# A change to a kernel

A Trainium2 kernel in raw Bass for eight cores. Each change is traced through the code before it is run; then its result is given, and at the end why.

## The inputs

From the reference program:

~~~python
kernel_name = 'mk_sandwich_d1_jaxref_2048_fbd073'
def setup_inputs(seed: int = 0):
    np.random.seed(seed)
    _w = jnp.asarray
    def _L0_attn_setup():
        import jax, jax.numpy as jnp
        import numpy as np
        D_INNER = 2048
        D_STATE = 16
        key = jax.random.key(seed)
        k1, k2 = jax.random.split(key)
        B, L = (4, 2048)
        x = jax.random.normal(k1, (B, L, D_INNER), dtype=jnp.float32)
        A_init = jnp.arange(1, D_STATE + 1, dtype=jnp.float32)
        A_log = jnp.log(jnp.broadcast_to(A_init[None, :], (D_INNER, D_STATE)))
        D = jnp.ones((D_INNER,), dtype=jnp.float32)
        fan_in = D_INNER
        bound = 1.0 / np.sqrt(fan_in)
        W_xproj = jax.random.uniform(k2, (D_INNER + 2 * D_STATE, D_INNER), minval=-bound, maxval=bound, dtype=jnp.float32)
        return {'x': x, 'A_log': A_log, 'D': D, 'W_xproj': W_xproj}
    _L0_attn_in = _L0_attn_setup()
    def _L0_ffn_setup():
        import jax, jax.numpy as jnp
        import numpy as np
        EPS_LN = 1e-05
        EPS_ACT = 1e-05
        EPS_W = 1e-08
        def _layer_norm(x):
            mu = jnp.mean(x, axis=-1, keepdims=True)
            xc = x - mu
            var = jnp.mean(xc * xc, axis=-1, keepdims=True)
            return xc * jax.lax.rsqrt(var + EPS_LN)
        def _activation_quant(x):
            scale = 127.0 / jnp.clip(jnp.max(jnp.abs(x), axis=-1, keepdims=True), EPS_ACT)
            return jnp.clip(jnp.round(x * scale), -128, 127) / scale
        def _weight_quant(w):
            scale = jnp.clip(jnp.mean(jnp.abs(w)), EPS_W)
            return jnp.clip(jnp.round(w / scale), -1, 1) * scale
        def _bitlinear(x, w, b):
            xn = _layer_norm(x)
            xq = _activation_quant(xn)
            wq = _weight_quant(w)
            return jnp.einsum('bsd,fd->bsf', xq, wq) + b
        key = jax.random.key(seed)
        k1, k2, k3, k4, k5 = jax.random.split(key, 5)
        d_model, d_ff = (2048, 8192)
        B, S = (4, 2048)
        x = jax.random.normal(k1, (B, S, d_model), dtype=jnp.float32)
        lim1 = 1.0 / np.sqrt(d_model)
        lim2 = 1.0 / np.sqrt(d_ff)
        w1 = jax.random.uniform(k2, (d_ff, d_model), jnp.float32, -lim1, lim1)
        b1 = jax.random.uniform(k3, (d_ff,), jnp.float32, -lim1, lim1)
        w2 = jax.random.uniform(k4, (d_model, d_ff), jnp.float32, -lim2, lim2)
        b2 = jax.random.uniform(k5, (d_model,), jnp.float32, -lim2, lim2)
        return {'x': x, 'w1': w1, 'b1': b1, 'w2': w2, 'b2': b2}
    _L0_ffn_in = _L0_ffn_setup()
    _d = {
        "L0_attn_x": _L0_attn_in["x"],
        "L0_attn_A_log": _L0_attn_in["A_log"],
        "L0_attn_D": _L0_attn_in["D"],
        "L0_attn_W_xproj": _L0_attn_in["W_xproj"],
        "L0_ffn_w1": _L0_ffn_in["w1"],
        "L0_ffn_b1": _L0_ffn_in["b1"],
        "L0_ffn_w2": _L0_ffn_in["w2"],
        "L0_ffn_b2": _L0_ffn_in["b2"],
    }
    _x0 = _d["L0_attn_x"]
    _d["L0_attn_x"] = jax.random.normal(jax.random.fold_in(jax.random.key(seed), 1), (8, 2048, 2048), dtype=_x0.dtype)
    del _x0
    return _d
~~~

## The kernel

This version passes the check below. Parts that the changes do not touch are left out, as marked.

~~~python
import contextlib
import numpy as np
import concourse.bass as bass
import concourse.mybir as mybir
from concourse.bass_utils import run_bass_kernel_spmd
F32 = mybir.dt.float32
BF16 = mybir.dt.bfloat16
FP8 = mybir.dt.float8e4
AF = mybir.ActivationFunctionType
ALU = mybir.AluOpType
AX = mybir.AxisListType
T = 2048
D = 2048
NST = 16
FF = 8192
TC = 256
NCH = T // TC
NTB = T // 128
ND = D // 128
NK = NCH * ND
# ... lines 21 to 28 left out
NPE = 4
NPC = 6
NGU = (NST - NPE) // 2
# ... lines 32 to 49 left out
def build_nc():
# ... lines 51 to 56 left out
    app_h = dram("app", [128, ND * NST], kind="ExternalInput")
# ... lines 58 to 68 left out
    bc_h = dram("bc_s", [NCH, 2 * NST * TC])
# ... lines 70 to 91 left out
    epsc = sb("epsc", 128, 1)
# ... lines 93 to 105 left out
    eps2c = sb("eps2c", 128, 1)
    base = place["at"]
    ps = [nc.alloc_psum_tensor(f"pb{i}", [128, 512], F32)[:, :] for i in range(8)]
    tbank = [ps[6].bitcast(BF16), ps[7].bitcast(BF16)]
# ... lines 110 to 112 left out
    wxt = [sb(f"wxt{i}", 128, ND * 128) for i in range(2)]
    xlt = [xlt0, sb("xlt1", 128, ND * TC)]
    bbf = sb("bbf", 128, (NST - NPE) * TC)
    diag = sb("diag", 128, 2 * NPE * 128)
    place["at"] = max(place["at"], xq1_at + NTB * D * 2)
    h0_at = place["at"]
    hbf0 = sb("hbf0", 128, NST * TC)
    c_at = place["at"]
    cbf = sb("cbf", 128, NST * TC)
    u_at = place["at"]
    ub = sb("ub", 128, (NST - NPE) * TC)
    asb = [sb(f"asb{i}", 128, 2 * TC) for i in range(NPE // 2)]
# ... lines 125 to 127 left out
    dtb = [sb(f"dtb{i}", 128, TC) for i in range(2)]
    h1_at = place["at"]
    hbf = [hbf0, sb("hbf1", 128, NST * TC)]
# ... lines 131 to 135 left out
    dxt = [sb(f"dxt{i}", 128, TC) for i in range(2)]
    dxx = [sb(f"dxx{i}", 128, TC) for i in range(2)]
    wxbc = sb("wxbcT", 128, ND * 32)
    app = sb("appT", 128, ND * NST)
    hst = sb("hst", 128, ND * NST)
    ws_at = place["at"]
    ws = [sb(f"wsl{i}", 128, WS) for i in range(2)]
    wq = [sb(f"wq{i}", 128, WS, FP8) for i in range(2)]
    dxq = [sb(f"dxq{i}", 128, TC) for i in range(2)]
    bcb = sb("bcb", 32, TC)
    ysd = sb("ysd", 128, TC)
# ... lines 147 to 156 stand in the diff
    w1s = [sbat(f"w1s{i}", 128, ND * 512, FP8, w1_at[i]) for i in range(3)]
    gp = [sbat(f"gp{i}", 128, 1024, F32, ws_at + 8192 + 4096 * i) for i in range(3)]
    xq2 = [sbat(f"xq2_{i}", 128, 1024, BF16, u_at + 8192 + 2048 * i) for i in range(2)]
    wqs = [sbat(f"wqs{i}", 128, W2S, FP8, u_at + 8192 + W2S * i) for i in range(4)]
    b1b = [sbat(f"b1b{i}", 128, 512, F32, sp_at + 2048 * i) for i in range(2)]
    hb = [sbat(f"hb{i}", 128, 512, F32, c_at + 2048 * i) for i in range(3)]
    gb = [sbat(f"gb{i}", 128, 512, F32, c_at + 6144 + 2048 * i) for i in range(4)]
    gbn = sbat("gbn", 128, NTB * NFS * 6, F32, ws_at)
    gmx = sbat("gmx", 128, NTB * NFS, F32, ws_at + 6144)
# ... lines 166 to 195 left out
    s_me = sem("misc_ev")
    s_wxl = [sem(f"wxt_in{i}") for i in range(2)]
    s_xp = sem("xproj")
    s_ab = sem("sp_abs")
    s_se = sem("sp_exp")
    s_sp = sem("sp_ln")
    s_dt = sem("dt_out")
# ... lines 203 to 206 left out
    s_cl = [sem(f"c_in{i}") for i in range(2)]
    s_a = sem("a_exp")
    s_u = sem("u_out")
    s_uq = sem("u_pe")
    s_dT = sem("dx_tr")
    s_de = sem("dx_tr_ev")
# ... lines 213 to 215 left out
    s_hc = sem("hc_out")
    s_hp = sem("h_end_pool")
    s_hcp = sem("hc_out_pool")
# ... lines 219 to 253 left out
    order = [("x", 0, g) for g in range(8)] + [("bc", 0), ("bt", 0)]
    for c in range(NCH):
        if c == 2:
            order.append(("w", 0))
        if c >= 1:
            order += [("q", 2 * c - 2, h) for h in range(2)]
            order += [("q", 2 * c - 1, h) for h in range(2)]
        if c + 1 < NCH:
            order += [("x", c + 1, g) for g in range(8)] + [("bc", c + 1), ("bt", c + 1)]
# ... lines 263 to 268 stand in the diff
    slices += [("round", 0, i) for i in range(NW)] + [("sum", 1, i) for i in range(4, NW)]
    first_of = {}
    at = 0
    for k in range(NK):
# ... lines 273 to 278 stand in the diff
        return w2_h[i // 16, :, (i % 16) * WS:(i % 16 + 1) * WS]
    nmr_order = [("x", 0)]
    for c in range(NCH):
        if c >= 1:
            nmr_order.append(("y", c - 1))
        if c + 1 < NCH:
            nmr_order.append(("x", c + 1))
    nmr_order.append(("y", NCH - 1))
    nmr_at = {key: i + 1 for i, key in enumerate(nmr_order)}
    late = (NTB - 2, NTB - 1)
    ff = [(fs, tb) for fs in range(2) for tb in range(NTB - 2)]
    ff += [(fs, tb) for fs in range(2) for tb in late]
# ... lines 291 to 304 left out
    def sp_wxt(e, k):
        if k >= 2:
            e.wait_ge(s_xp, k - 1)
        e.dma_start(out=wxt[k % 2], in_=wxpt_h[k % ND, :, :]).then_inc(s_wxl[k % 2], 16)
# ... lines 309 to 312 left out
    def sp_bc_store(e, c):
        evicted(e, ("bc", c))
        e.dma_start(out=bc_h[c, :].rearrange("(n t) -> n t", n=32),
                    in_=bcb[0:32, :]).then_inc(s_bcs, 16)
    def sp_b_loads(e, c):
        e.wait_ge(s_bcs, 16 * (c + 1))
        for g in range(NGU):
            if c >= 1:
                e.wait_ge(s_u, NGU * (c * ND - 1) + g + 1)
            at = (NPE + 2 * g) * TC
# ... lines 323 to 339 stand in the diff
    def sp_xq_store(e, tb):
        evicted(e, ("q", tb, 1))
        e.dma_start(out=xq1_h[tb, :, :], in_=xqs).then_inc(s_xst, 16)
    def sp_ssm(e):
        sp_tokens(e, 0)
        e.dma_start(out=wxbc, in_=wxbc_h[:, :]).then_inc(s_wxb, 16)
        sp_wxt(e, 0)
        sp_wxt(e, 1)
        sp_weight(e, 0)
# ... lines 349 to 362 stand in the diff
            if dh == 5 and c >= 1:
                sp_xq_store(e, 2 * c - 2)
            if dh == 5 and c + 1 < NCH:
                if c >= 1:
                    e.wait_ge(s_xq, 2 * c)
                else:
                    e.wait_ge(s_mt, misc[("x", 0, 7)] + 1)
                sp_tokens(e, c + 1)
            if dh == 6 and c >= 1:
                sp_xq_store(e, 2 * c - 1)
            if dh == 12:
                if c + 1 < NCH:
                    e.wait_ge(s_mt, misc[("x", c + 1, 7)] + 1)
                else:
                    e.wait_ge(s_xq, 2 * c)
                sp_tokens(e, c)
            for n in range(first_of[k], first_of[k + 1]):
                if slices[n][0] == "round":
                    sp_weight_store(e, n)
            for n in range(first_of[k] + 2, min(first_of[k + 1] + 2, first_of[NK])):
# ... lines 383 to 389 stand in the diff
                    in_=xq1_h[4 * q:4 * q + n, :, :].rearrange("b p d -> p b d")
                    ).then_inc(s_x1l[q], 16)
    def sp_w1(e, fs):
        e.dma_start(out=w1s[fs % 3], in_=wq1_h[fs, :, :]).then_inc(s_w1l[fs % 3], 16)
    def sp_b1(e, fs):
        e.dma_start(out=b1b[fs % 2], in_=b1_h[fs * 512:(fs + 1) * 512]
                    .partition_broadcast(128)).then_inc(s_b1[fs % 2], 16)
    def sp_first(e):
        e.wait_ge(s_xst, 16 * (NTB - 2))
        e.wait_ge(s_xp, NK)
        sp_xq1(e, 0, 4)
        sp_xq1(e, 1, 4)
        e.wait_ge(s_dtx, NK)
        e.wait_ge(s_dxx, NK)
        sp_xq1(e, 2, 4)
        e.wait_ge(s_u, NGU * NK)
# ... lines 406 to 408 left out
        e.wait_ge(s_ys, NK - 1)
        sp_w1(e, 1)
        sp_w1(e, 2)
        e.wait_ge(s_a, NST * NK)
        for fs in range(2):
            sp_b1(e, fs)
        e.wait_ge(s_sc, NST * NK)
# ... lines 416 to 442 left out
    def sp_ffn(e):
        for i, (fs, tb) in enumerate(ff):
# ... lines 445 to 447 left out
                if i == 8:
                    for t in late:
                        sp_r1_store(e, t)
                if i == 2 * NTB - 4:
                    e.wait_ge(s_wo, first_of[NK])
# ... lines 453 to 478 left out
        e.dma_start(out=b2b, in_=b2_h[:].partition_broadcast(128)).then_inc(s_b2, 16)
# ... lines 480 to 490 left out
    def rstd_of(e, k, lo, n, eps):
        e.wait_ge(s_var, k + 1)
        e.activation(out=lnv[:, lo:lo + n], in_=vag[:, 2 * lo + 1:2 * (lo + n):2], func=AF.Ln,
                     bias=eps[:, 0:1]).then_inc(s_lv, 1)
        e.wait_ge(s_lv, k + 1)
        e.activation(out=rpw[:, lo:lo + n], in_=lnv[:, lo:lo + n], func=AF.Exp,
                     scale=halfn[:, 0:1]).then_inc(s_pow, 1)
    def act_slice(e, n, step):
        kind, m, i = slices[n]
        if kind == "sum":
            e.wait_ge(s_wl[n % 2], 16 * (n // 2 + 1))
            e.activation(out=ws[n % 2], in_=ws[n % 2], func=AF.Abs,
                         accum_out=wsum[:, m * NW + i:m * NW + i + 1]).then_inc(s_wo, 1)
        elif step == 0:
            e.wait_ge(s_wl[n % 2], 16 * (n // 2 + 1))
            if i == 0:
                e.wait_ge(s_wi, 1)
            e.activation(out=ws[n % 2], in_=ws[n % 2], func=AF.Identity,
                         scale=winv[:, 0:1], bias=magp[:, 0:1]).then_inc(s_wv, 1)
        else:
            e.wait_ge(s_wv, i + 1)
            if i >= 2:
                e.wait_ge(s_wst[i % 2], 16 * (i // 2))
            e.activation(out=wq[i % 2], in_=ws[n % 2], func=AF.Sign, bias=magn[:, 0:1],
# ... lines 515 to 521 stand in the diff
            tt, q = divmod(g, 4)
            if c >= 2 and g == 0:
                e.wait_ge(s_dtx, ND * (c - 1))
                e.wait_ge(s_dxx, ND * (c - 1))
                e.wait_ge(s_xp, ND * (c - 1))
            dst = xlt[c % 2].rearrange("p (a t) -> p a t", t=TC)
            e.activation(out=dst[:, 4 * q:4 * q + 4, tt * 128:(tt + 1) * 128],
                         in_=src.rearrange("p (a t) -> p a t", t=128),
                         func=AF.Copy).then_inc(s_me, 1)
        elif key[0] == "bc":
            c = key[1]
            if c >= 1:
                e.wait_ge(s_bcs, 16 * c)
                e.wait_ge(s_mt, misc[("bt", c - 1)] + 1)
            e.activation(out=bcb[0:32, :], in_=src[0:32, 0:TC], func=AF.Copy).then_inc(s_me, 1)
        elif key[0] == "bt":
            c = key[1]
            if c >= 1:
                e.wait_ge(s_dg, c)
            e.activation(out=bts.rearrange("p (b n) -> p b n", b=2),
                         in_=src[:, 0:64].rearrange("p (b n) -> p b n", b=2)[:, :, 0:NPE],
                         func=AF.Copy).then_inc(s_me, 1)
        elif key[0] == "q":
            _, tb, h = key
            if h == 0 and tb >= 1 and tb not in late:
                e.wait_ge(s_xst, 16 * tb)
            if tb in late:
                dst = xq1t[:, tb * D + h * 1024:tb * D + (h + 1) * 1024]
            else:
                dst = xqs[:, h * 1024:(h + 1) * 1024]
            e.activation(out=dst, in_=src.bitcast(BF16), func=AF.Copy).then_inc(s_me, 1)
        else:
            m = key[1]
            e.activation(out=wtot[:, m:m + 1], in_=src[:, 0:1], func=AF.Copy).then_inc(s_me, 1)
# ... lines 556 to 562 stand in the diff
            dst = ysd.rearrange("p (t d) -> p t d", t=2)
        else:
            dst = ybf.rearrange("p (t d) -> p t d", t=2)[:, :, dh * 128:(dh + 1) * 128]
        e.activation(out=dst, in_=y_ps.rearrange("p (t d) -> p t d", t=2),
                     func=AF.Copy).then_inc(s_ye, 1)
    def act_y_first(e, c):
        e.wait_ge(s_r1, 2 * c)
        e.wait_ge(s_ye, ND * c + 1)
        e.activation(out=ybf.rearrange("p (t d) -> p t d", t=2)[:, :, 0:128],
                     in_=ysd.rearrange("p (t d) -> p t d", t=2), func=AF.Copy).then_inc(s_yc, 1)
    def act_softplus(e, k, step):
        sp_ = spt[k % 2]
        if step == 0:
# ... lines 576 to 582 stand in the diff
        else:
            e.wait_ge(s_se, k + 1)
            e.activation(out=sp_, in_=sp_, func=AF.Ln, bias=1.0).then_inc(s_sp, 1)
    def act_decay(e, k, n):
        g = 16 * k + n
        dh = k % ND
        if n == 0:
            e.wait_ge(s_dt, k + 1)
        if n < NPE:
            dst = asb[n // 2][:, (n % 2) * TC:(n % 2 + 1) * TC]
            if k >= 1 and n % 2 == 0:
                e.wait_ge(s_sc, g - 14)
        else:
            dst = a_ps[g % 8]
            if g >= 8 and n % 2 == 0:
                e.wait_ge(s_sc, g - 6)
        e.activation(out=dst, in_=dtb[k % 2], func=AF.Exp,
                     scale=app[:, dh * NST + n:dh * NST + n + 1]).then_inc(s_a, 1)
    def act_dx_evict(e, k):
# ... lines 602 to 608 stand in the diff
            e.wait_ge(s_ys, k - 1)
        e.activation(out=dxx[k % 2], in_=xlt[c % 2][:, dh * TC:(dh + 1) * TC],
                     func=AF.Identity, scale=dpp[:, dh:dh + 1]).then_inc(s_dxx, 1)
    def act_rest(e, k):
        c, dh = divmod(k, ND)
        if dh == 1 and c >= 1:
            act_norm_y(e, c - 1)
# ... lines 616 to 638 stand in the diff
            e.activation(out=tok[tt], in_=tok[tt], func=AF.Identity, scale=rpw[:, tt:tt + 1],
                         bias=nmr[:, tt:tt + 1]).then_inc(s_xap, 1)
    def act_round(e, tb):
        tk = tok[tb % 2]
        e.wait_ge(s_qa, tb + 1)
        e.activation(out=tk, in_=tk, func=AF.Identity, scale=sst[:, 5:6],
                     bias=magp[:, 0:1]).then_inc(s_qr, 1)
        if tb >= 1:
# ... lines 647 to 649 left out
    def act_ssm(e):
        kr = 0
        e.wait_ge(s_app, 16)
        e.activation(out=app, in_=app, func=AF.Exp).then_inc(s_ea, 1)
        e.wait_ge(s_const, 5)
        rstd_of(e, kr, 0, 2, epsc)
        kr += 1
        act_norm_x(e, 0)
        for g in range(8):
# ... lines 659 to 688 stand in the diff
            if k + 1 < NK:
                act_dxx(e, k + 1)
# ... lines 691 to 702 stand in the diff
        act_y(e, NK - 1)
        act_evict(e, ("w", 1))
        rstd_of(e, kr, 0, 2, epsc)
        act_norm_y(e, NCH - 1)
        return kr + 1
    def act_norm_y(e, c):
        e.wait_ge(s_nmr, nmr_at[("y", c)])
        for tt in range(2):
# ... lines 711 to 713 left out
    def act_v2(e, j):
# ... lines 715 to 718 left out
        if dq < 2:
            dst = w2s[dq][:, (j % 32) * W2S:(j % 32 + 1) * W2S]
        else:
            dst = wqs[j % 4]
# ... lines 723 to 725 left out
        e.activation(out=dst, in_=gp[j % 3], func=AF.Sign, bias=magn[:, 0:1],
                     saturate=False).then_inc(s_v2s, 1)
    def act_t2(e, tile, k):
# ... lines 729 to 738 left out
        e.activation(out=xq2t[tile % 2][:, k * 1024:(k + 1) * 1024], in_=tbank[g % 2],
                     func=AF.Copy).then_inc(s_x2e, 1)
    def act_ffn(e, kr):
        for i in range(NG1):
# ... lines 743 to 749 left out
            if i == 6:
                rstd_of(e, kr, 0, 2, eps2c)
                kr += 1
            if i == 12:
                act_round(e, late[0])
            if i == 17:
                act_evict(e, ("q", late[0], 0))
                act_evict(e, ("q", late[0], 1))
            if i == 18:
                act_round(e, late[1])
            if i == 24:
                act_evict(e, ("q", late[1], 0))
                act_evict(e, ("q", late[1], 1))
            if v2_at(i) is not None:
                act_v2(e, v2_at(i))
            if i - (NG1 - NTB) == 1:
                rstd_of(e, kr, 0, 1, epsc)
            if 4 <= i - (NG1 - NTB) < 12:
                act_t2(e, 0, i - (NG1 - NTB) - 4)
        rstd_of(e, kr + 1, 1, NTB - 1, epsc)
        for tile in range(NTB):
# ... lines 771 to 773 left out
            rstd_of(e, kr + 2 + tile, tile, 1, epsc)
    def act(e):
        kr = act_ssm(e)
        act_ffn(e, kr)
    def dve(e):
# ... lines 779 to 783 left out
        def stats2(src0, src1):
            ch.settle()
            for t, src in enumerate((src0, src1)):
                for i in range(4):
                    ch.mark(e.bn_stats(bnst[:, 24 * t + 6 * i:24 * t + 6 * (i + 1)],
                                       src[:, 512 * i:512 * (i + 1)]))
# ... lines 790 to 805 left out
        def weight_sum(m):
            e.wait_ge(s_wo, NW if m == 0 else first_of[NK])
            e.reduce_sum(sst[:, 6 + m:7 + m], wsum[:, m * NW:(m + 1) * NW],
                         AX.X).then_inc(s_wr, 1)
        def weight_scale(m):
            evicted(e, ("w", m))
# ... lines 812 to 815 left out
        def norm_x(c, part):
            if part == 0:
# ... lines 818 to 826 left out
        def finish_y(c, part):
            if part == 0:
                e.wait_ge(s_ye, ND * (c + 1))
                stats2(ybf[:, 0:D], ybf[:, D:2 * D])
            elif part == 1:
                for tt in range(2):
                    yt = ybf[:, tt * D:(tt + 1) * D]
                    e.wait_ge(s_yn, 2 * c + tt + 1)
                    e.wait_ge(s_tl[tt], 16 * min(2 * c + 3, 2 * NCH))
                    e.tensor_add(tok[tt], yt, tok[tt]).then_inc(s_r1, 1)
            elif part == 2:
                e.wait_ge(s_r1, 2 * c + 2)
                stats2(tok[0], tok[1])
            else:
                tt = part - 3
# ... lines 842 to 848 left out
                if tb >= 1:
                    e.wait_ge(s_qr, tb)
                scales(sst[:, 4:5], rpw[:, tt:tt + 1], 1, 0, LN2, sst[:, 5:6],
                       dq1[:, tb:tb + 1], gtm)
                if tb in late:
                    put(e.tensor_scalar(out=dq1[:, tb:tb + 1], in0=dq1[:, tb:tb + 1],
                                        scalar1=wsc[:, 0:1], scalar2=None, op0=ALU.mult))
                e.engine_nop().then_inc(s_qa, 1)
# ... lines 857 to 865 stand in the diff
            if c >= 1:
                e.wait_ge(s_uq, NPE // 2 * c * ND)
            e.tensor_mul(diag.rearrange("p (n t) -> p n t", n=2 * NPE),
                         bts.unsqueeze(2).to_broadcast([128, 2 * NPE, 128]),
                         ident.unsqueeze(1).to_broadcast([128, 2 * NPE, 128])).then_inc(s_dg, 1)
        def ssm():
            norm_x(0, 0)
            norm_x(0, 1)
# ... lines 874 to 879 stand in the diff
                    finish_y(c - 1, 0)
                if dh == 2 and c >= 1:
                    finish_y(c - 1, 2)
                if dh == 7 and c + 1 < NCH:
                    norm_x(c + 1, 0)
                if k == 2 * ND:
                    weight_sum(0)
                if k == 2 * ND + 2:
# ... lines 888 to 890 left out
                    e.wait_ge(s_ys, k - 1)
                if c >= 1:
                    e.wait_ge(s_hs, k - ND + 1)
                    e.wait_ge(s_hp, k - ND + 1)
                for n in range(NST):
                    g = 16 * k + n
                    if n % 2 == 0:
                        if n < NPE:
# ... lines 899 to 905 stand in the diff
                    else:
                        decay = a_ps[g % 8]
                        gain = ub[:, (n - NPE) * TC:(n - NPE + 1) * TC]
                    e.tensor_tensor_scan(
# ... lines 910 to 917 stand in the diff
                        neg_mean()
                    if n == 12 and dh == 7 and c + 1 < NCH:
                        norm_x(c + 1, 1)
                e.wait_ge(s_sc, 16 * (k + 1))
                e.tensor_copy(hst[:, dh * NST + NPC:(dh + 1) * NST],
                              h[:, (NPC + 1) * TC - 1:NST * TC:TC]).then_inc(s_hs, 1)
                if dh == 0:
                    e.wait_ge(s_cl[1], 16 * (c + 1))
                e.wait_ge(s_hs, k + 1)
                e.tensor_mul(h[:, NPC * TC:NST * TC], h[:, NPC * TC:NST * TC],
                             cbf[:, NPC * TC:NST * TC]).then_inc(s_hc, 1)
# ... lines 929 to 934 left out
                if k == NK - 4:
# ... lines 936 to 939 left out
            finish_y(NCH - 1, 0)
# ... lines 941 to 964 left out
        def g_scales(lo, n):
            e.wait_ge(s_pow, vr.n)
            scales(gam[:, lo:lo + n], rpw[:, lo:lo + n], n, 1, 1.0, qa2[:, lo:lo + n],
                   dq2[:, lo:lo + n], gtm)
            put(e.tensor_copy(mn2[:, lo:lo + n], vag[:, 2 * lo:2 * (lo + n):2]))
# ... lines 970 to 981 left out
        def ffn1():
            for i, (fs, tb) in enumerate(ff):
                if i == 1:
                    neg_mean()
                if i == 5:
                    finish_y(NCH - 1, 1)
                if i == 7:
                    finish_y(NCH - 1, 2)
                if i == 13:
                    finish_y(NCH - 1, 3)
                if i == 19:
                    finish_y(NCH - 1, 4)
# ... lines 994 to 998 left out
                e.scalar_tensor_tensor(out=hb[i % 3], in0=ps[i % 4], scalar=dq1[:, tb:tb + 1],
# ... lines 1000 to 1013 left out
        def ffn2():
            for tile in range(NTB):
                for dq in range(NDQ):
# ... lines 1017 to 1022 left out
                    e.scalar_tensor_tensor(out=yb[:, dq * 512:(dq + 1) * 512], in0=ps[dq],
# ... lines 1024 to 1039 left out
        e.memset(epsc, EPS).then_inc(s_const, 1)
# ... lines 1041 to 1043 left out
        e.memset(eps2c, EPS2).then_inc(s_const, 1)
# ... lines 1045 to 1050 left out
    def pool_dx(e, k):
        c, dh = divmod(k, ND)
        e.wait_ge(s_dt, k + 1)
        if k >= 2:
            e.wait_ge(s_u, NGU * (k - 1))
            e.wait_ge(s_dT, k - 1)
        e.tensor_mul(dxt[k % 2], dtb[k % 2],
                     xlt[c % 2][:, dh * TC:(dh + 1) * TC]).then_inc(s_dtx, 1)
    def pool_u(e, k, g):
        c, dh = divmod(k, ND)
        if dh == 0:
            e.wait_ge(s_bl[g], 16 * (c + 1))
        if k >= 1:
            e.wait_ge(s_sc, 16 * (k - 1) + NPE + 2 * g + 2)
        if g == 0:
            e.wait_ge(s_dtx, k + 1)
        e.tensor_mul(ub[:, 2 * g * TC:2 * (g + 1) * TC].rearrange("p (n t) -> p n t", n=2),
                     dxt[k % 2].unsqueeze(1).to_broadcast([128, 2, TC]),
                     bbf[:, 2 * g * TC:2 * (g + 1) * TC]
                     .rearrange("p (n t) -> p n t", n=2)).then_inc(s_u, 1)
    def pool_hc(e, k):
        c, dh = divmod(k, ND)
        h = hbf[k % 2]
        e.wait_ge(s_sc, 16 * k + NPC)
        e.tensor_copy(hst[:, dh * NST:dh * NST + NPC],
                      h[:, TC - 1:NPC * TC:TC]).then_inc(s_hp, 1)
        if dh == 0:
            e.wait_ge(s_cl[0], 16 * (c + 1))
        e.wait_ge(s_hp, k + 1)
        e.tensor_mul(h[:, 0:NPC * TC], h[:, 0:NPC * TC], cbf[:, 0:NPC * TC]).then_inc(s_hcp, 1)
    def pool(e):
# ... lines 1082 to 1094 stand in the diff
        for tile in range(NTB):
            if tile >= 1:
                e.wait_ge(s_os, 16 * tile)
            e.dma_start(out=res, in_=r1_h[tile, :, :]).then_inc(s_rl, 16)
            e.wait_ge(s_o, tile + 1)
            e.dma_start(out=out_h[tile * 128:(tile + 1) * 128, :], in_=res).then_inc(s_os, 16)
# ... lines 1101 to 1109 stand in the diff
            e.wait_ge(s_xap, 2 * c + tt + 1)
            for j in range(4):
                dc = 4 * q + j
                mm = e.matmul(dst[:, j * 128:(j + 1) * 128],
                              tok[tt][:, dc * 128:(dc + 1) * 128], ident[:, :],
                              start=True, stop=True, is_transpose=True)
        elif key[0] == "bt":
            c = key[1]
            evicted(e, ("bc", c))
            for tb in range(2):
                mm = e.matmul(dst[:, tb * 32:(tb + 1) * 32], bcb[0:32, tb * 128:(tb + 1) * 128],
                              ident[0:32, 0:32], start=True, stop=True, is_transpose=True)
        elif key[0] == "q":
            _, tb, h = key
            e.wait_ge(s_xq, tb + 1)
            for j in range(8):
                dc = h * 8 + j
                mm = e.matmul(dst.bitcast(BF16)[:, j * 128:(j + 1) * 128],
                              xqb[:, dc * 128:(dc + 1) * 128], identb[:, :],
                              start=True, stop=True, is_transpose=True)
        else:
            m = key[1]
            e.wait_ge(s_wr, m + 1)
            mm = e.matmul(dst[:, 0:1], ones[:, :], sst[:, 6 + m:7 + m], start=True, stop=True)
# ... lines 1134 to 1143 stand in the diff
                          xlt[c % 2][:, dc * TC:(dc + 1) * TC],
                          start=(dc == 0), stop=(dc == ND - 1))
        if half == 1:
# ... lines 1147 to 1156 stand in the diff
        c, dh = divmod(k, ND)
        e.wait_ge(s_de, k + 1)
        if dh == 0:
            e.wait_ge(s_dg, c + 1)
        for j in range(NPE // 2):
            if k >= 1:
                e.wait_ge(s_sc, 16 * (k - 1) + 2 * j + 10)
            dst = ps[j].rearrange("p (n t) -> p n t", n=2)
            for tb in range(2):
                at = (tb * NPE + 2 * j) * 128
                mm = e.matmul(dst[:, :, tb * 128:(tb + 1) * 128],
                              dxq[k % 2][:, tb * 128:(tb + 1) * 128],
# ... lines 1169 to 1186 stand in the diff
        e.wait_ge(s_hc, k + 1)
# ... lines 1188 to 1194 stand in the diff
                e.matmul(dst, h[:, n * TC + tt * 128:n * TC + (tt + 1) * 128], ident[:, :],
                         start=(n == 0), stop=False, is_transpose=True)
            mm = e.matmul(dst, dxx[k % 2][:, tt * 128:(tt + 1) * 128], ident[:, :],
                          start=False, stop=True, is_transpose=True)
        mm.then_inc(s_ys, 1)
    def pe_ssm(e):
        for g in range(8):
            pe_misc(e, ("x", 0, g))
        e.wait_ge(s_wxb, 16)
# ... lines 1204 to 1238 stand in the diff
        pe_misc(e, ("w", 1))
    def pe_t2(e, tile, k):
        g = tile * 8 + k
        e.wait_ge(s_xq2, g + 1)
        if g >= 2:
            e.wait_ge(s_x2e, g - 1)
        for j in range(8):
            mm = e.matmul(tbank[g % 2][:, j * 128:(j + 1) * 128],
                          xq2[g % 2][:, j * 128:(j + 1) * 128], identb[:, :],
                          start=True, stop=True, is_transpose=True)
        mm.then_inc(s_t2, 1)
    def pe_ffn(e):
        for i, (fs, tb) in enumerate(ff):
                if i == 18:
                    pe_misc(e, ("q", late[0], 0))
                    pe_misc(e, ("q", late[0], 1))
                if i == 25:
                    pe_misc(e, ("q", late[1], 0))
                    pe_misc(e, ("q", late[1], 1))
                if tb == 0:
                    e.wait_ge(s_w1l[fs % 3], 16 * (fs // 3 + 1))
                if fs == 0 and tb in late:
                    evicted(e, ("q", tb, 1))
                elif fs == 0 and tb % 4 == 0:
# ... lines 1263 to 1265 left out
                for dc in range(ND):
                    mm = e.matmul(ps[i % 4],
                                  xq1t[:, tb * D + dc * 128:tb * D + (dc + 1) * 128],
                                  w1s[fs % 3][:, dc * 512:(dc + 1) * 512],
                                  start=(dc == 0), stop=(dc == ND - 1))
                mm.then_inc(s_m1, 1)
                if fs == NFS - 1 and 4 <= tb < 12:
                    pe_t2(e, 0, tb - 4)
        for tile in range(NTB):
            for dq in range(NDQ):
# ... lines 1276 to 1283 left out
                for fc in range(NFC):
                    if dq == 0 and fc % 8 == 0:
                        e.wait_ge(s_x2e, tile * 8 + fc // 8 + 1)
                    mm = e.matmul(ps[dq], xq2t[tile % 2][:, fc * 128:(fc + 1) * 128],
                                  w2s[dq][:, fc * 512:(fc + 1) * 512],
                                  start=(fc == 0), stop=(fc == NFC - 1))
                    if fc == NFC - 1:
                        mm.then_inc(s_m2, 1)
# ... lines 1292 to 1307 left out
def _host_prep(L0_attn_A_log, L0_attn_D, L0_attn_W_xproj, L0_ffn_w1, L0_ffn_w2):
# ... lines 1309 to 1315 left out
    return {
# ... lines 1317 to 1320 left out
        "app": np.ascontiguousarray(
            alog.reshape(ND, 128, NST).transpose(1, 0, 2).reshape(128, ND * NST)),
# ... lines 1323 to 1341 left out
~~~

## The check

Each version is built for the chip and then run in the instruction-level simulator with its race detector on. The run must end, and the outputs must be finite and agree with the reference within bounds. A version can fail by a data race, a semaphore race, a deadlock, NaN or inf, wrong values, a read of memory that it has not written, or a refusal by the build. The simulator fills memory that was never written with NaN and refuses most reads of bytes that still belong to an earlier tile.

## Change 1, to the kernel above

~~~diff
--- before.py
+++ after.py
@@ -147,10 +147,9 @@
     bts = sb("bts", 128, 2 * NPE)
     dpp = sb("dppT", 128, ND)
     a_ps = [ps[i // 2][:, (i % 2) * TC:(i % 2 + 1) * TC] for i in range(8)]
-    x_ps = ps[4][:, 0:TC]
+    x_ps = [ps[4][:, 0:TC], ps[6][:, 0:TC]]
+    d_ps = [ps[4][:, TC:2 * TC], ps[6][:, TC:2 * TC]]
     y_ps = ps[5][:, 0:TC]
-    d_ps = ps[5][:, TC:2 * TC]
-    m_ps = [ps[6], ps[7]]
     w2_at = [h1_at, y_at, xq1_at, xq1_at + 32768]
     xq1t = sbat("xq1t", 128, NTB * D, BF16, xq1_at)
     w1_at = [u_at, h0_at, h0_at + 8192]
@@ -263,6 +262,8 @@
     order.append(("w", 1))
     order += [("q", NTB - 2, h) for h in range(2)] + [("q", NTB - 1, h) for h in range(2)]
     misc = {key: i for i, key in enumerate(order)}
+    def m_ps(key):
+        return ps[6] if key in (("q", NTB - 2, 0), ("q", NTB - 1, 0)) else ps[7]
     def evicted(e, key):
         e.wait_ge(s_me, misc[key] + 1)
     slices = [("sum", 0, i) for i in range(NW)] + [("sum", 1, i) for i in range(4)]
@@ -273,6 +274,15 @@
         first_of[k] = at
         at += 1 if slices[at][0] == "round" else 2
     first_of[NK] = at
+    a_order = [(0, n) for n in range(8)]
+    for k in range(NK):
+        for n in range(8, NST, 2):
+            a_order += [(k, n), (k, n + 1)]
+            if n - 8 < NPE and k + 1 < NK:
+                a_order += [(k + 1, n - 8), (k + 1, n - 7)]
+        if k + 1 < NK:
+            a_order += [(k + 1, n) for n in range(NPE, 8)]
+    a_at = {kn: i + 1 for i, kn in enumerate(a_order)}
     def w_src(m, i):
         if m == 0:
             return w1_h[i // 4, :, (i % 4) * WS:(i % 4 + 1) * WS]
@@ -323,17 +333,18 @@
             e.dma_start(out=bbf[:, 2 * g * TC:2 * (g + 1) * TC],
                         in_=bc_h[c, at:at + 2 * TC].partition_broadcast(128)
                         ).then_inc(s_bl[g], 16)
-    def sp_c_loads(e, c):
-        if c >= 1:
-            e.wait_ge(s_hcp, c * ND)
-        e.dma_start(out=cbf[:, 0:NPC * TC],
-                    in_=bc_h[c, 4096:4096 + NPC * TC].partition_broadcast(128)
-                    ).then_inc(s_cl[0], 16)
-        if c >= 1:
-            e.wait_ge(s_hc, c * ND)
-        e.dma_start(out=cbf[:, NPC * TC:NST * TC],
-                    in_=bc_h[c, 4096 + NPC * TC:8192].partition_broadcast(128)
-                    ).then_inc(s_cl[1], 16)
+    def sp_c_load(e, c, part):
+        if part == 0:
+            if c >= 1:
+                e.wait_ge(s_hcp, c * ND)
+            lo, hi = 0, NPC * TC
+        else:
+            if c >= 1:
+                e.wait_ge(s_hc, c * ND)
+            lo, hi = NPC * TC, NST * TC
+        e.dma_start(out=cbf[:, lo:hi],
+                    in_=bc_h[c, 4096 + lo:4096 + hi].partition_broadcast(128)
+                    ).then_inc(s_cl[part], 16)
     def sp_r1_store(e, tb):
         e.wait_ge(s_r1, tb + 1)
         e.dma_start(out=r1_h[tb, :, :], in_=tok[tb % 2]).then_inc(s_rst[tb % 2], 16)
@@ -349,14 +360,15 @@
         sp_weight(e, 1)
         sp_bc_store(e, 0)
         sp_b_loads(e, 0)
-        sp_c_loads(e, 0)
+        sp_c_load(e, 0, 0)
+        sp_c_load(e, 0, 1)
         sp_wxt(e, 2)
         for k in range(NK):
             c, dh = divmod(k, ND)
-            if dh == 0 and c >= 1:
-                sp_c_loads(e, c)
             if k + 3 < NK:
                 sp_wxt(e, k + 3)
+            if dh == 0 and c >= 1:
+                sp_c_load(e, c, 1)
             if dh == 2 and c >= 1:
                 sp_r1_store(e, 2 * c - 2)
                 sp_r1_store(e, 2 * c - 1)
@@ -383,7 +395,9 @@
                 sp_weight(e, n)
             if dh == 14 and c + 1 < NCH:
                 sp_bc_store(e, c + 1)
+            if dh == 15 and c + 1 < NCH:
                 sp_b_loads(e, c + 1)
+                sp_c_load(e, c + 1, 0)
         sp_first(e)
     def sp_xq1(e, q, n):
         e.dma_start(out=xq1t.rearrange("p (b d) -> p b d", b=NTB)[:, 4 * q:4 * q + n, :],
@@ -515,7 +529,7 @@
                          saturate=False).then_inc(s_wo, 1)
     def act_evict(e, key):
         i = misc[key]
-        src = m_ps[i % 2]
+        src = m_ps(key)
         e.wait_ge(s_mt, i + 1)
         if key[0] == "x":
             _, c, g = key
@@ -556,7 +570,6 @@
     def act_y(e, k):
         c, dh = divmod(k, ND)
         e.wait_ge(s_ys, k + 1)
-        e.wait_ge(s_dT, min(k + 3, NK))
         if dh == 0 and c >= 1:
             if c >= 2:
                 e.wait_ge(s_yc, c - 1)
@@ -576,7 +589,7 @@
             e.wait_ge(s_xp, k + 1)
             if k >= 2:
                 e.wait_ge(s_dt, k - 1)
-            e.activation(out=sp_, in_=x_ps, func=AF.Abs).then_inc(s_ab, 1)
+            e.activation(out=sp_, in_=x_ps[k % 2], func=AF.Abs).then_inc(s_ab, 1)
         elif step == 1:
             e.wait_ge(s_ab, k + 1)
             e.activation(out=sp_, in_=sp_, func=AF.Exp, scale=-1.0).then_inc(s_se, 1)
@@ -602,7 +615,7 @@
         e.wait_ge(s_dT, k + 1)
         if k >= 2:
             e.wait_ge(s_uq, NPE // 2 * (k - 1))
-        e.activation(out=dxq[k % 2], in_=d_ps, func=AF.Copy).then_inc(s_de, 1)
+        e.activation(out=dxq[k % 2], in_=d_ps[k % 2], func=AF.Copy).then_inc(s_de, 1)
     def act_dxx(e, k):
         c, dh = divmod(k, ND)
         if k >= 2:
@@ -616,23 +629,26 @@
         if dh == 3 and c >= 1:
             act_round(e, 2 * c - 2)
         if dh == 4 and c >= 1:
-            act_evict(e, ("q", 2 * c - 2, 0))
             act_evict(e, ("q", 2 * c - 2, 1))
             act_round(e, 2 * c - 1)
         if dh == 5 and c >= 1:
-            act_evict(e, ("q", 2 * c - 1, 0))
             act_evict(e, ("q", 2 * c - 1, 1))
         if dh == 7 and c + 1 < NCH:
             act_norm_x(e, c + 1)
         if k == 2 * ND:
             act_evict(e, ("w", 0))
         if 8 <= dh <= 11 and c + 1 < NCH:
-            act_evict(e, ("x", c + 1, 2 * (dh - 8)))
             act_evict(e, ("x", c + 1, 2 * (dh - 8) + 1))
         if dh == 13 and c + 1 < NCH:
             act_evict(e, ("bc", c + 1))
         if dh == 14 and c + 1 < NCH:
             act_evict(e, ("bt", c + 1))
+    def act_early(e, k):
+        c, dh = divmod(k, ND)
+        if dh in (4, 5) and c >= 1:
+            act_evict(e, ("q", 2 * c - 6 + dh, 0))
+        if 8 <= dh <= 11 and c + 1 < NCH:
+            act_evict(e, ("x", c + 1, 2 * (dh - 8)))
     def act_norm_x(e, c):
         e.wait_ge(s_nmr, nmr_at[("x", c)])
         for tt in range(2):
@@ -659,30 +675,35 @@
             act_evict(e, ("x", 0, g))
         act_evict(e, ("bc", 0))
         act_evict(e, ("bt", 0))
-        for step in range(3):
-            act_softplus(e, 0, step)
+        for k in range(2):
+            for step in range(3):
+                act_softplus(e, k, step)
         e.wait_ge(s_an, 1)
         e.wait_ge(s_dpp, 16)
         for n in range(8):
             act_decay(e, 0, n)
         act_dx_evict(e, 0)
         act_dxx(e, 0)
-        for step in range(3):
-            act_softplus(e, 1, step)
         for k in range(NK):
             c, dh = divmod(k, ND)
             first, end = first_of[k], first_of[k + 1]
-            for n in range(8, NST):
+            if k + 1 < NK:
+                act_dx_evict(e, k + 1)
+            for n in range(8, NST, 2):
                 act_decay(e, k, n)
+                act_decay(e, k, n + 1)
+                if n < 14 and k + 2 < NK:
+                    act_softplus(e, k + 2, (n - 8) // 2)
+                if n - 8 < NPE and k + 1 < NK:
+                    act_decay(e, k + 1, n - 8)
+                    act_decay(e, k + 1, n - 7)
+                if n == 10:
+                    act_early(e, k)
+                if n == 10 and (dh in (1, 2) and c >= 1 or dh == 7 and c + 1 < NCH):
+                    rstd_of(e, kr, 0, 2, epsc if dh != 2 else eps2c)
+                    kr += 1
                 if n == 12 and dh == 2 and c >= 1:
                     act_y_first(e, c)
-                if n == 11 and (dh in (1, 2) and c >= 1 or dh == 7 and c + 1 < NCH):
-                    rstd_of(e, kr, 0, 2, epsc if dh != 2 else eps2c)
-                    kr += 1
-            if k + 1 < NK:
-                act_dx_evict(e, k + 1)
-                for n in range(NPE):
-                    act_decay(e, k + 1, n)
             if k >= 1:
                 act_y(e, k - 1)
             act_rest(e, k)
@@ -691,12 +712,9 @@
             heavy = c >= 1 and dh in (1, 3, 4) or dh == 7
             if not heavy:
                 act_slice(e, first, 0)
-            for step in range(3):
-                if k + 2 < NK:
-                    act_softplus(e, k + 2, step)
-                if k + 1 < NK and step < 2:
-                    act_decay(e, k + 1, NPE + 2 * step)
-                    act_decay(e, k + 1, NPE + 2 * step + 1)
+            if k + 1 < NK:
+                for n in range(NPE, 8):
+                    act_decay(e, k + 1, n)
             if heavy:
                 act_slice(e, first, 0)
             act_slice(e, end - 1, 1)
@@ -857,9 +875,9 @@
         def step_size(k):
             e.wait_ge(s_sp, k + 1)
             if k >= 2:
-                e.wait_ge(s_a, 16 * (k - 1))
+                e.wait_ge(s_a, a_at[(k - 2, NST - 1)])
                 e.wait_ge(s_dtx, k - 1)
-            e.scalar_tensor_tensor(out=dtb[k % 2], in0=x_ps, scalar=0.0,
+            e.scalar_tensor_tensor(out=dtb[k % 2], in0=x_ps[k % 2], scalar=0.0,
                                    in1=spt[k % 2], op0=ALU.max, op1=ALU.add).then_inc(s_dt, 1)
         def b_diag(c):
             evicted(e, ("bt", c))
@@ -874,6 +892,7 @@
             e.wait_ge(s_ident, 16)
             b_diag(0)
             step_size(0)
+            step_size(1)
             for k in range(NK):
                 c, dh = divmod(k, ND)
                 if dh == 1 and c >= 1:
@@ -899,7 +918,7 @@
                             e.wait_ge(s_uq, NPE // 2 * k + n // 2 + 1)
                         else:
                             e.wait_ge(s_u, NGU * k + (n - NPE) // 2 + 1)
-                        e.wait_ge(s_a, g + 2)
+                        e.wait_ge(s_a, a_at[(k, n + 1)])
                     if n < NPE:
                         decay = asb[n // 2][:, (n % 2) * TC:(n % 2 + 1) * TC]
                         gain = a_ps[g % 8]
@@ -910,8 +929,8 @@
                         out=h[:, n * TC:(n + 1) * TC], data0=decay, data1=gain,
                         initial=hst[:, dh * NST + n:dh * NST + n + 1],
                         op0=ALU.mult, op1=ALU.add).then_inc(s_sc, 1)
-                    if n == 1 and k + 1 < NK:
-                        step_size(k + 1)
+                    if n == 13 and k + 2 < NK:
+                        step_size(k + 2)
                     if n == 8 and dh == 15 and c + 1 < NCH:
                         b_diag(c + 1)
                     if n == 12 and dh == 1 and c >= 1:
@@ -1082,13 +1101,14 @@
         pool_dx(e, 0)
         for g in range(NGU):
             pool_u(e, 0, g)
+        pool_dx(e, 1)
         for k in range(NK):
-            if k + 1 < NK:
-                pool_dx(e, k + 1)
             pool_hc(e, k)
             if k + 1 < NK:
                 for g in range(NGU):
                     if g == 2:
+                        if k + 2 < NK:
+                            pool_dx(e, k + 2)
                         e.wait_ge(s_hc, k + 1)
                     pool_u(e, k + 1, g)
         e.wait_ge(s_gx, NG1)
@@ -1101,9 +1121,11 @@
         e.wait_ge(s_os, 16 * NTB)
     def pe_misc(e, key):
         i = misc[key]
-        dst = m_ps[i % 2]
-        if i >= 2:
+        dst = m_ps(key)
+        if key[0] == "q" and key[1] in late:
             e.wait_ge(s_me, i - 1)
+        elif i >= 1:
+            e.wait_ge(s_me, i)
         if key[0] == "x":
             _, c, g = key
             tt, q = divmod(g, 4)
@@ -1134,10 +1156,10 @@
         mm.then_inc(s_mt, 1)
     def pe_bc(e, c, half):
         i = misc[("bc", c)]
-        dst = m_ps[i % 2]
+        dst = m_ps(("bc", c))
         if half == 0:
-            if i >= 2:
-                e.wait_ge(s_me, i - 1)
+            if i >= 1:
+                e.wait_ge(s_me, i)
             evicted(e, ("x", c, 7))
         for dc in range(8 * half, 8 * half + 8):
             mm = e.matmul(dst[0:32, 0:TC], wxbc[:, dc * 32:(dc + 1) * 32],
@@ -1147,10 +1169,8 @@
             mm.then_inc(s_mt, 1)
     def pe_dx(e, k):
         e.wait_ge(s_dtx, k + 1)
-        if k >= 1:
-            e.wait_ge(s_de, k)
         for tb in range(2):
-            mm = e.matmul(d_ps[:, tb * 128:(tb + 1) * 128], dxt[k % 2][:, tb * 128:(tb + 1) * 128],
+            mm = e.matmul(d_ps[k % 2][:, tb * 128:(tb + 1) * 128], dxt[k % 2][:, tb * 128:(tb + 1) * 128],
                           ident[:, :], start=True, stop=True, is_transpose=True)
         mm.then_inc(s_dT, 1)
     def pe_u(e, k):
@@ -1169,18 +1189,20 @@
                               diag[:, at:at + 256].rearrange("p (n t) -> p n t", n=2),
                               start=True, stop=True)
             mm.then_inc(s_uq, 1)
-    def pe_xproj(e, k):
+    def pe_xproj(e, k, half):
         c, dh = divmod(k, ND)
-        e.wait_ge(s_wxl[k % 2], 16 * (k // 2 + 1))
-        if k >= 1:
-            e.wait_ge(s_dt, k)
-        if dh == 0:
-            evicted(e, ("x", c, 7))
-        for dc in range(ND):
-            mm = e.matmul(x_ps, wxt[k % 2][:, dc * 128:(dc + 1) * 128],
+        if half == 0:
+            e.wait_ge(s_wxl[k % 2], 16 * (k // 2 + 1))
+            if k >= 2:
+                e.wait_ge(s_de, k - 1)
+            if dh == 0:
+                evicted(e, ("x", c, 7))
+        for dc in range(8 * half, 8 * half + 8):
+            mm = e.matmul(x_ps[k % 2], wxt[k % 2][:, dc * 128:(dc + 1) * 128],
                           xlt[c % 2][:, dc * TC:(dc + 1) * TC],
                           start=(dc == 0), stop=(dc == ND - 1))
-        mm.then_inc(s_xp, 1)
+        if half == 1:
+            mm.then_inc(s_xp, 1)
     def pe_ysum(e, k):
         h = hbf[k % 2]
         e.wait_ge(s_hcp, k + 1)
@@ -1188,7 +1210,6 @@
         e.wait_ge(s_dxx, k + 1)
         if k >= 1:
             e.wait_ge(s_ye, k)
-        e.wait_ge(s_de, min(k + 2, NK))
         for tt in range(2):
             dst = y_ps[:, tt * 128:(tt + 1) * 128]
             for n in range(NST):
@@ -1204,35 +1225,37 @@
         pe_bc(e, 0, 0)
         pe_bc(e, 0, 1)
         pe_misc(e, ("bt", 0))
-        pe_xproj(e, 0)
-        pe_xproj(e, 1)
+        for k in range(2):
+            pe_xproj(e, k, 0)
+            pe_xproj(e, k, 1)
         pe_dx(e, 0)
         pe_u(e, 0)
         for k in range(NK):
             c, dh = divmod(k, ND)
-            if k >= 1:
-                pe_ysum(e, k - 1)
+            if k + 2 < NK:
+                pe_xproj(e, k + 2, 0)
             if k + 1 < NK:
                 pe_dx(e, k + 1)
+            if k + 2 < NK:
+                pe_xproj(e, k + 2, 1)
             if k == 2 * ND:
                 pe_misc(e, ("w", 0))
-            if dh == 4 and c >= 1:
-                pe_misc(e, ("q", 2 * c - 2, 0))
-                pe_misc(e, ("q", 2 * c - 2, 1))
-            if dh == 5 and c >= 1:
-                pe_misc(e, ("q", 2 * c - 1, 0))
-                pe_misc(e, ("q", 2 * c - 1, 1))
+            if dh in (4, 5) and c >= 1:
+                pe_misc(e, ("q", 2 * c - 6 + dh, 0))
             if 8 <= dh <= 11 and c + 1 < NCH:
                 pe_misc(e, ("x", c + 1, 2 * (dh - 8)))
-                pe_misc(e, ("x", c + 1, 2 * (dh - 8) + 1))
             if dh == 12 and c + 1 < NCH:
                 pe_bc(e, c + 1, 0)
             if dh == 13 and c + 1 < NCH:
                 pe_bc(e, c + 1, 1)
             if dh == 14 and c + 1 < NCH:
                 pe_misc(e, ("bt", c + 1))
-            if k + 2 < NK:
-                pe_xproj(e, k + 2)
+            if k >= 1:
+                pe_ysum(e, k - 1)
+            if dh in (4, 5) and c >= 1:
+                pe_misc(e, ("q", 2 * c - 6 + dh, 1))
+            if 8 <= dh <= 11 and c + 1 < NCH:
+                pe_misc(e, ("x", c + 1, 2 * (dh - 8) + 1))
             if k + 1 < NK:
                 pe_u(e, k + 1)
         pe_ysum(e, NK - 1)
~~~

### Trace

1. Hunks in order.
- PSUM map: `x_ps` and `d_ps` become pairs in ps4 and ps6, `y_ps` has ps5 alone, and the `m_ps` list goes.
- `m_ps(key)`: ps7, except ps6 for the two late half-0 q keys.
- `a_order`/`a_at`: position of each decay in the `s_a` count.
- `sp_c_load(c, part)`: part 0 now at dh 15 with `sp_b_loads`; part 1 stays at dh 0, after `sp_wxt`.
- ACT: `act_y` loses its `s_dT` wait; softplus and dx eviction are indexed by k%2; half-0 evictions move to `act_early`; decay order changes.
- DVE: `step_size(k+2)` at n 13, `step_size(1)` up front, waits through `a_at`.
- Pool: `pool_dx(k+2)` at g 2, `pool_dx(1)` before the loop.
- PE: `pe_misc`/`pe_bc` waits, `pe_dx` loses its `s_de` wait, xproj is halved, `pe_ysum` loses its `s_de` wait and moves later.

2. Does `a_at` match ACT's issue order? ACT starts with (0,0..7). At k=0 it issues 8,9, then (1,0),(1,1), then 10,11, then (1,2),(1,3), then 12..15, and after the slice (1,4..7). `a_order` lists the same, so a_at[(0,9)]=10, (1,1)=12, (0,11)=14, (0,15)=20, (1,7)=24. At k=127 only 8..15 remain, total 2048 = `NST * NK`. One engine increments `s_a`, so each threshold names one instruction.

3. Decay overwrites. (k+1,0) writes `asb[0]` after `s_sc` ≥ 16(k+1)-14 = 16k+2, scans 0 and 1 of k. (k+1,2) waits 16k+4. (k+1,4) has g=16k+20 and waits 16k+14, which frees ps2 after scans 12,13; (k+1,6) waits 16k+16, freeing ps3. (k,8) waits 16k+2 for ps0. `pe_u(k+1)` writes ps0 after 16k+10 and ps1 after 16k+12, when scans 8..11 have read the decays there. Banks 0 to 3 are never held by two engines at once.

4. Bank k%2 of ps4/ps6, the main question: can PE write while ACT or DVE still reads? `pe_xproj(k+2, 0)` has `e.wait_ge(s_de, k - 1)` with its own k, that is `s_de` ≥ k+1, eviction of dx(k). That eviction follows `s_dT` k+1, `pe_dx(k)` follows `s_dtx` k+1, `pool_dx(k)` follows `s_dt` k+1, and `step_size(k)` follows `s_sp` k+1 and so Abs(k). All three readers are finished. For k+2=2: `s_de` ≥ 1, dx(0) evicted from ps4. For k=0,1 the banks are fresh, because the early misc work uses ps7.

5. `pe_dx(k+1)` stands between the halves of xproj(k+2). Does its `start=True` clear an open group's bits? The Trainium skill says a first matmul clears the whole 2 KiB bank over its quadrants. xproj(4) accumulates in ps4 while dx(3) goes to ps6, so the banks differ. Within one bank, xproj(k) is complete before dx(k), which waits `s_dtx` and therefore `step_size(k)`. The old d data (k-2) was evicted before xproj(k) began, so the dropped `s_de` wait is covered.

6. Reads by two engines of one bank. Abs(k) and `step_size(k)` are ordered by `s_sp`, `step_size(k)` and dx eviction by `s_dt`, `s_dtx`, `s_dT`. ps5 now has only ysum and `act_y`, ordered by `s_ys` and `s_ye`, so the removed waits there protected nothing that remains.

7. `dtb`, `spt`, `dxt`. `step_size(k+2)` waits a_at[(k,15)], last of the k decays, and `s_dtx` ≥ k+1, Pool's read. Softplus(k+2) waits `s_dt` ≥ k+1 before rewriting `spt`. `pool_dx(k+2)` waits `s_u` ≥ NGU*(k+1) and `s_dT` ≥ k+1, both readers of `dxt[k%2]`. `dxq[(k+1)%2]` waits `s_uq` ≥ 2k, which is `pe_u(k-1)`.

8. Misc on one bank. Outside the late keys, each `pe_misc` waits `s_me` ≥ i, the previous eviction. PE order for c≥1: w at k=32, q(2c-2,0), q(2c-2,1), then 2c-1, x 0..7, bc, bt; `2 * c - 6 + dh` gives 2c-2 at dh 4 and 2c-1 at dh 5. ACT evicts in that order. `pe_bc` spans dh 12 and 13 on ps7 with no other misc between. Late keys: with w1 at index i, q(14,0) on ps6 waits `s_me` ≥ i, q(14,1) on ps7 waits i+1 (w1 evicted), q(15,0) waits i+2 (q(14,0) evicted), q(15,1) waits i+3. The ps6 SSM readers ended before `pe_u(127)`, which waits `s_de` 128.

9. Deadlock, middle trip k. PE: xproj(k+2) needs dx(k) evicted in ACT trip k-1 and wxt(k+2), issued in SP trip k-1. dx(k+1) needs `pool_dx(k+1)` from Pool trip k-1, which needs `step_size(k+1)` from DVE trip k-1. ACT then evicts dx(k+1), issues 8,9, and softplus(k+2,0) needs xproj(k+2), which precedes every misc and ysum wait. DVE n 13 needs softplus(k+2,2), after decay (k,13), and decays 14,15, which wait only 16k+8. Pool's g 2 stop needs DVE n 13, and DVE to n 15 uses only `s_u` from Pool's previous trip. No cycle here.

10. `act_early` at n 10, dh 4: PE issues q(2c-2,0) before ysum(k-1), needing `act_round` in ACT trip dh 3. At dh 5, eviction waits `s_xst` 16(2c-1): that store is in SP trip dh 5, after q(2c-2,1) was evicted at ACT dh 4 and before that trip's token waits. Half 1 waits for the early eviction, then `act_rest` takes it, after `act_y(k-1)`, whose ysum precedes half 1 on PE. Closed. At k=32 w needs `weight_sum(0)` at the start of DVE trip 32, which needs nothing later from PE than ysum(30).

11. SP at dh 15, K=(c+1)*16: `sp_b_loads` waits `s_u` to NGU*K, reached in Pool trip K-2; part 0 waits `s_hcp` ≥ K, Pool trip K-1. Weight loads and wxt(K+2) are already issued above. wxt(K+3) at SP trip K is wanted only by PE trip K+1. Part 0 follows the `s_bcs` wait in `sp_b_loads`; part 1 waits `s_hc` ≥ 16c. Slices 4096+lo..hi equal the old ones.

12. First and last trips. ACT does softplus 0 and 1 before any wait on Pool; DVE does `step_size` 0, 1; Pool dx(0), u(0), dx(1). PE trip 0 waits `s_de` 1, given after eight free decays. At k=126,127 the guards `k + 2 < NK` agree across PE, ACT, DVE and Pool, so counts end at 128 each.

13. Weighing. Some finish_y placements and FFN waits lie in omitted lines, which the diff leaves in place. The riskiest new access is xproj(k+2) into a bank that also holds dx(k); `e.wait_ge(s_de, k - 1)` closes it. No fault was found, so the forecast is a pass.

Verdict before the run: it passes the check (chance of passing: 85 in 100).

### Result

The version passed the check. It also gave the right result on a Trainium2 chip.

## Why change 1 passed

A near version deadlocked:

~~~text
DeadlockException: Deadlock detected!
simulate(): machine quiescent with 5 timeline(s) still parked — deadlock:
  Core 0: DVE is stuck at I-16581 (EventSemaphore, just before kernel.py:927): a_exp (Sem145) is 2048 and must be >= 2050. Everything found on this core that adds to it has run; ACT I-8451 (Activation, kernel.py:611) is the last in program order.
  Core 0: PE is stuck at I-31924 (EventSemaphore, just before kernel.py:1215): hc_out (Sem153) is 127 and must be >= 128. DVE I-16591 (TensorTensor, kernel.py:945) would add 1, but comes 10 instructions after I-16581, where DVE is stuck.
[cut]
~~~

From that version to this one:

~~~diff
--- before.py
+++ after.py
@@ -279,7 +279,8 @@
         for n in range(8, NST, 2):
             a_order += [(k, n), (k, n + 1)]
-            if n - 8 < NPE:
+            if n - 8 < NPE and k + 1 < NK:
                 a_order += [(k + 1, n - 8), (k + 1, n - 7)]
-        a_order += [(k + 1, n) for n in range(NPE, 8)]
+        if k + 1 < NK:
+            a_order += [(k + 1, n) for n in range(NPE, 8)]
     a_at = {kn: i + 1 for i, kn in enumerate(a_order)}
     def w_src(m, i):
~~~

The near version broke at the last trip of the decay order. `step_size` and the scan loop wait on `s_a` for positions in `a_order`, a list that must repeat what ACT issues. ACT guards its look-ahead decays with `k + 1 < NK`, and `a_order` carries the same guard in both places, so trip 127 adds only decays 8 to 15 and the list ends at 2048, which is `NST * NK`.

The near version lacked that guard. Up to (127,9) it still gave 2042. Then (128,0) and (128,1), which ACT never issues, moved (127,11) to 2046, and (128,2) and (128,3) moved (127,13) to 2050. The scan at n 12 of trip 127 waits `a_at[(k, n + 1)]`, so it asked for 2050 when ACT's total is 2048. That is the message: `a_exp` "is 2048 and must be >= 2050", with everything that adds to it already run. PE then waits for `hc_out` 128, which DVE would give only later.

The rule comes from the code and the message: a threshold above the sum of all increments never passes.

The trace in hindsight. The forecast was right. Step 2 decided it: it replayed ACT's issue order against `a_order` and closed the end with "At k=127 only 8..15 remain, total 2048". The near run shows that a list with an awaited position above this count deadlocks.



Steps 4 to 8 closed the shared banks ps4 and ps6, the buffers and ps7. The passing run settles these, and the deadlock doubts of steps 9 to 12, for the simulator; the chip run gave the right result as well. Step 13 names omitted `finish_y` placements and FFN waits as resting on lines left out; step 9 also leans on those placements.

To carry over. When waits take thresholds from a list that mirrors an engine's issue order, replay both through the last trip and compare the list's end with the engine's total; a look-ahead guard on one side must stand on the other wherever its entries come before an awaited position.
